# A change to a kernel

A Trainium2 kernel in raw Bass. Each change is traced through the code before it is run; then its result is given, and at the end why.

## The inputs

The reference program's inputs, by name, type and shape:

~~~text
x: float32 [8, 56, 256]
ctx_1024: float32 [8, 1500, 128]
mask_BxS2_bf1: bool [8, 1500]
L0_xattn_Wq: float32 [256, 2048]
L0_xattn_Wk: float32 [128, 2048]
L0_xattn_Wv: float32 [128, 2048]
L0_xattn_Wo: float32 [2048, 256]
L0_xattn_gq: float32 [128]
L0_xattn_gk: float32 [128]
L0_ffn_w_fc: float32 [1024, 256]
L0_ffn_w_proj: float32 [256, 1024]
L1_xattn_Wq: float32 [256, 2048]
L1_xattn_Wk: float32 [128, 1024]
L1_xattn_Wv: float32 [128, 1024]
L1_xattn_Wo: float32 [2048, 256]
L1_ffn_gate_w: float32 [8, 256]
L1_ffn_w_gate: float32 [8, 256, 176]
L1_ffn_w_up: float32 [8, 256, 176]
L1_ffn_w_down: float32 [8, 176, 256]
L1_ffn_sw_gate: float32 [256, 352]
L1_ffn_sw_up: float32 [256, 352]
L1_ffn_sw_down: float32 [352, 256]
~~~

## The kernel

This version passes the check below. Parts that the changes do not touch are left out, as marked.

~~~python
# ... lines 1 to 3 stand in the diff
ALU = mybir.AluOpType
ACT = mybir.ActivationFunctionType
AX = mybir.AxisListType
F32 = mybir.dt.float32
F16 = mybir.dt.float16
U8 = mybir.dt.uint8
B, SQ, DM = 8, 56, 256
SK, CD = 1500, 128
# ... lines 12 to 18 stand in the diff
HU = 8
QU = HU * SQ
QJ = QU // TP
NU = B * H // HU
SW = KT * QU
FF = 4 * DM
FO = FF // 128
E, EI = 8, 176
IT = 88
# ... lines 28 to 33 stand in the diff
        return
    eng.wait_ge(sem, value)
def build(nc, x, ctx, mask, Wq0, Wk0, Wv0, Wo0, gq, gk, w_fc, w_proj,
          Wq1, Wk1, Wv1, Wo1, gate_w, w_gate, w_up, w_down, sw_gate, sw_up, sw_down, out):
    with ExitStack() as st:
        def sb(name, shape, dt=F32):
            return st.enter_context(nc.sbuf_tensor(name, shape, dt))
        def ps(name, shape, dt=F32):
# ... lines 42 to 73 stand in the diff
        mv = sb("mv", [TP, NT, 2])
        lnv = sb("lnv", [TP, NT])
        lnr = sb("lnr", [TP, NT])
# ... lines 77 to 80 left out
        wsum = sb("wsum", [128, 2])
        gam = sb("gam", [128, 2])
        thr = sb("thr", [128, 2, 2])
        amx = sb("amx", [TP, NT])
# ... lines 85 to 90 stand in the diff
            return (0, 2)[u % 2] if l == 0 else u % 3
        wq_sb = S0[:, 0:KK * H * HD].rearrange("p (k n) -> p k n", k=KK)
        qn = S0[0:TP, 4096:5120]
# ... lines 94 to 108 left out
        wfc_sb = wbuf[:, 0:2048].rearrange("p (o d) -> p o d", o=FO)
        wpj_sb = wbuf[:, 2048:4096].rearrange("p (o d) -> p o d", o=KK)
        t_fc = wbuf[:, 4096:5120].bitcast(F16).rearrange("p (o d) -> p o d", o=FO)
# ... lines 112 to 118 stand in the diff
        zT = S1[:, 3584:3584 + 896].bitcast(F16).rearrange("p (l k t) -> p l k t", l=2, k=KK)
        hbuf = qk_flat.bitcast(F32)[0:TP, 0:NT * FF] \
# ... lines 121 to 134 left out
        rsm = moe[0:TP, 8532:8536]
# ... lines 136 to 142 stand in the diff
        pk = ps("pk", [128, 2, 1024])
        praw = ps("praw", [128, 2, 512])
        pA = ps("pA", [128, 512])
        pB = ps("pB", [128, 512])
# ... lines 147 to 152 stand in the diff
        ld_ctx = [sem(f"ld_ctx{b}") for b in range(B)]
# ... lines 154 to 156 left out
        idz, consts, chain, pchain = sem("idz"), sem("consts"), sem("chain"), sem("pchain")
# ... lines 158 to 163 stand in the diff
                                                                sem("qn_ready"), sem("qT_ps"), sem("qT_ready"))
        qk_ps, qk_hi, qk_lo = sem("qk_ps"), sem("qk_hi"), sem("qk_lo")
        k_ps, k_sq, k_red, k_var, k_rstd = sem("k_ps"), sem("k_sq"), sem("k_red"), sem("k_var"), sem("k_rstd")
        k_ln, k_r0, k_newton = sem("k_ln"), sem("k_r0"), sem("k_newton")
        mask_ready, mbias_ready, ctx_masked = sem("mask_ready"), sem("mbias_ready"), sem("ctx_masked")
        class Attn:
            def __init__(self, l):
                self.raw = sem(f"raw{l}")
                self.score = sem(f"score{l}")
                self.mstep = sem(f"mstep{l}")
                self.maccT = sem(f"maccT{l}")
                self.mcol = sem(f"mcol{l}")
                self.mbc = sem(f"mbc{l}")
# ... lines 177 to 186 stand in the diff
                self.y = sem(f"y{l}")
                self.x = sem(f"x{l}")
        at = [Attn(0), Attn(1)]
        wabs, wsum_ps, gam_ready, tern, ternT_ps, ternT = (sem("wabs"), sem("wsum_ps"), sem("gam_ready"),
# ... lines 191 to 194 left out
        gwT_ps, gwT_ready, lg_ps, lg_sub, lg_exp, comb_ready = (sem("gwT_ps"), sem("gwT_ready"), sem("lg_ps"),
# ... lines 196 to 202 stand in the diff
            xv = x.rearrange("b s d -> (b s) d").rearrange("(j p) d -> p j d", p=TP)
# ... lines 204 to 235 stand in the diff
                sp.dma_start(wg_sb[:, e], w_gate[e].rearrange("(k p) i -> p k i", p=128)).then_inc(ld_moe, 16)
                sp.dma_start(wu_sb[:, e], w_up[e].rearrange("(k p) i -> p k i", p=128)).then_inc(ld_moe, 16)
# ... lines 238 to 244 stand in the diff
            wait(sp, ye_used, NT * (E + 1))
            sp.dma_start(ov, x_sb[:, :, :]).then_inc(stored, 16)
            sp.wait_ge(stored, 16)
        @block.gpsimd
        def _(pool):
            pool.memset(ident[:, :], 0.0).then_inc(idz, 1)
            pool.memset(ident16[:, :], 0.0).then_inc(idz, 1)
            pool.wait_ge(idz, 2)
            for m in (ident, ident16):
# ... lines 254 to 261 stand in the diff
            ln_pow(0)
# ... lines 263 to 298 stand in the diff
            pool.affine_select(out=tri, in_=tri, compare_op=ALU.is_gt, fill=0.0, base=0,
                               pattern=[[1, E], [-1, E]], channel_multiplier=0).then_inc(tri_ready, 1)
            ln_pow(5)
        @block.tensor
        def _(pe):
            def transpose(out_, in_, idn):
                k = in_.shape[0]
                return pe.transpose(out_, in_, idn[0:k, 0:k])
            def stream_T(n, ready, count):
                wait(pe, ready, count)
                for k in range(KK):
# ... lines 310 to 316 stand in the diff
                for i in range(4):
                    h = 4 * q + i
                    mm = transpose(bank[q % 2][:, i * 128:(i + 1) * 128], wk_sb[:, h * 128:(h + 1) * 128], ident)
                mm.then_inc(wkT_ps, 1)
            def context_T(b):
                pe.wait_ge(ld_ctx[b], 16)
                for q in range(3):
# ... lines 324 to 330 stand in the diff
                for i in range(HU):
# ... lines 332 to 369 left out
            def keys(b, g, before=None):
                u = 2 * b + g
                for t in range(KT):
                    if before:
                        before(t)
                    wait(pe, k_sq, u * KT + t - 1)
                    for n in range(2):
                        o = pk[0:KP, t % 2, n * 512:(n + 1) * 512]
                        c0 = g * 1024 + n * 512
                        for i, (lc, lw) in enumerate(((0, 0), (0, 1), (1, 0))):
                            mm = pe.matmul(o, ctxT[:, lc, b, t, :], wk16[:, lw, c0:c0 + 512],
                                           start=(i == 0), stop=(i == 2))
                    mm.then_inc(k_ps, 1)
# ... lines 383 to 392 left out
            def max_T(l, u):
                a = at[l]
                pe.wait_ge(a.mstep, (KT - 1) * (u + 1))
                for j in range(QJ):
                    mm = transpose(pA[0:TP, j * KP:(j + 1) * KP], macc[:, j * TP:(j + 1) * TP], ident)
                mm.then_inc(a.maccT, 1)
            def max_spread(l, u):
# ... lines 400 to 456 stand in the diff
            with pe.Fori(1, B - 1) as b:
                for g in range(2):
                    step0(b, g, None)
# ... lines 460 to 468 stand in the diff
                pe.wait_ge(ld_wvo[l], 32)
                for h in range(H + 1):
# ... lines 471 to 477 left out
                    if h > 0:
# ... lines 479 to 485 left out
                        if h == H:
# ... lines 487 to 494 stand in the diff
            for q in range(8):
# ... lines 496 to 553 left out
                fold(1, g)
# ... lines 555 to 587 stand in the diff
                mm = transpose(pA[:, k * E:(k + 1) * E], gw_sb[:, k * 128:(k + 1) * 128], ident)
            mm.then_inc(gwT_ps, 1)
            pe.wait_ge(at[1].x, NT)
# ... lines 591 to 622 left out
        def _(act):
# ... lines 624 to 636 left out
            def fold_hi(l, g):
                for i in range(HU):
                    n = l * H + g * HU + i
                    act.wait_ge(qk_ps, n + 1)
                    act.activation(qk[:, :, g, 0, i * SQ:(i + 1) * SQ],
                                   fold_bank(l, n).rearrange("p (b q) -> p b q", b=B),
                                   ACT.Copy).then_inc(qk_hi, 1)
            for g in range(2):
                for j in range(NT):
                    i = g * NT + j
                    act.wait_ge(q_ps, i + 1)
# ... lines 648 to 653 stand in the diff
                        if g == 1 and j == 0 and n == 0:
                            act.wait_ge(qk_ps, HU)
                        pt = pA if n == 0 else pB
                        act.activation(qT[0][:, 4 * n:4 * n + 4, j * TP:(j + 1) * TP],
                                       pt[:, 0:4 * TP].rearrange("p (h t) -> p h t", h=4),
                                       ACT.Copy).then_inc(qT_ready, 1)
                if g == 0:
                    fold_hi(0, 0)
            def square(u, t):
# ... lines 663 to 680 stand in the diff
                act.wait_ge(k_ln, u + 1)
                act.activation(krstd[:, :, :], ktmp[:, :, :], ACT.Exp, scale=-0.5).then_inc(k_r0, 1)
            act.wait_ge(wkT_ps, 4)
            act.wait_ge(wk_lo, 1)
            for t in range(KT):
                square(0, t)
            key_r0(0)
# ... lines 688 to 702 stand in the diff
                step0(0, g, g)
            with act.Fori(1, B - 1) as b:
                for g in range(2):
                    step0(b, g, None)
# ... lines 707 to 716 stand in the diff
                    act.wait_ge(a.oT_ps, h + 1)
                    act.activation(oT[l][:, h % 2, :], praw[:, h % 2, 0:TOK], ACT.Copy).then_inc(a.oT, 1)
# ... lines 719 to 738 left out
            for g in range(2):
                for i in range(HU):
# ... lines 741 to 744 left out
                    act.activation(qT[1][:, i, :], bank[m % 2][:, 0:TOK], ACT.Copy).then_inc(qT_ready, 1)
                fold_hi(1, g)
            def step1(b, g, mb, slot, n):
# ... lines 748 to 775 stand in the diff
                act.activation(xnT[:, k, :], bank[2 + k][:, 0:TOK], ACT.Copy).then_inc(xnT_ready, 1)
            act.wait_ge(lg_sub, 1)
            act.activation(ex, lg, ACT.Exp).then_inc(lg_exp, 1)
# ... lines 779 to 783 left out
        def _(dve):
# ... lines 785 to 832 left out
            for g in range(2):
                for j in range(NT):
# ... lines 835 to 841 left out
                    dve.tensor_tensor(qn.rearrange("p (h d) -> p h d", h=HU),
                                      pk[0:TP, i % 2, :].rearrange("p (h d) -> p h d", h=HU),
                                      qrstd[:, :].unsqueeze(2).broadcast_to([TP, HU, HD]),
                                      ALU.mult).then_inc(qn_ready, 1)
                if g == 0:
                    fold_lo(0, 0)
# ... lines 848 to 854 stand in the diff
                dve.tensor_reduce(ssq[:, t, :], sq[0:KP, t % 2, :].rearrange("p (h d) -> p h d", h=HU),
                                  AX.X, ALU.add).then_inc(k_red, 1)
# ... lines 857 to 870 left out
            def max_col(l, u):
                a = at[l]
                dve.wait_ge(a.maccT, u + 1)
                dve.tensor_reduce(mcol[:, :], pA[0:TP, 0:QJ * KP].rearrange("p (j s) -> p j s", j=QJ), AX.X,
                                  ALU.max).then_inc(a.mcol, 1)
            def subtract(l, u, slot, c):
# ... lines 877 to 898 stand in the diff
                dve.scalar_tensor_tensor(out=t, in0=r0, scalar=-0.5, in1=r0, op0=ALU.mult,
                                         op1=ALU.mult).then_inc(k_newton, 1)
                dve.wait_ge(k_newton, 2 * u + 1)
                dve.tensor_tensor(t, t, v, ALU.mult).then_inc(k_newton, 1)
# ... lines 903 to 910 left out
            def step0(b, g, n):
                a, u = at[0], 2 * b + g
                s = tiles(slot_of(0, g)).rearrange("p t (h q) -> p t h q", h=HU)
                dve.wait_ge(k_rstd, u + 1)
# ... lines 915 to 927 stand in the diff
# ... lines 928 to 932 left out
                for t in range(m, KT):
# ... lines 934 to 942 stand in the diff
            with dve.Fori(1, B - 1) as b:
                for g in range(2):
# ... lines 945 to 952 stand in the diff
                    dve.tensor_tensor(x_sb[:, j, :], bank[j][0:TP, 0:DM], x_sb[:, j, :],
                                      ALU.add).then_inc(at[l].x, 1)
                dve.wait_ge(at[l].x, NT)
            dve.wait_ge(wsum_ps, 1)
# ... lines 957 to 1022 left out
            for q in range(2):
                dve.wait_ge(wkT_ps, 5 + q)
                dve.tensor_copy(wkT[1][:, 4 * q:4 * q + 4, :],
                                (pA if q == 0 else pB)[:, :].rearrange("p (h c) -> p h c", h=4)).then_inc(wkT_ready, 1)
            normalise(4, x_sb, xn, 1e-5, xn_ready)
            for g in range(2):
# ... lines 1029 to 1054 stand in the diff
            dve.tensor_copy(gwT, pA[:, 0:KK * E].rearrange("p (k e) -> p k e", k=KK)).then_inc(gwT_ready, 1)
# ... lines 1056 to 1058 left out
            dve.tensor_tensor(lg, pl, rmx.unsqueeze(2).broadcast_to([TP, NT, E]), ALU.subtract).then_inc(lg_sub, 1)
# ... lines 1060 to 1064 left out
            own = lg.unsqueeze(3).broadcast_to([TP, NT, E, E])
# ... lines 1066 to 1111 left out
~~~

## The check

Each version is built for the chip and then run in the instruction-level simulator with its race detector on. The run must end, and the outputs must be finite and agree with the reference within bounds. A version can fail by a data race, a semaphore race, a deadlock, NaN or inf, wrong values, a read of memory that it has not written, or a refusal by the build. The simulator fills memory that was never written with NaN and refuses most reads of bytes that still belong to an earlier tile. The race detector takes semaphore waits and drains, with what follows from them, as order. Queue order serves between TensorE's matmuls and transposes, except in the row-tile case below; on another engine it does not order a compute instruction's write after an earlier compute instruction's read, whatever the distance. It also counts as data races, when nothing orders them, two engines on one PSUM bank and 32-partition quadrant, reads included; two matmuls from different row tiles of one tiling mode into one bank and quadrant; and two Pool instructions in which different Q7 cores both read or both write the same 16 partitions, the cores being counted from each operand's start partition. A wait on an engine's compute instruction covers its earlier compute instructions. Most reads of SBUF or PSUM bytes last written under another tensor's name are refused, padding included.

## Change 1, to the kernel above

~~~diff
--- before.py
+++ after.py
@@ -1,3 +1,4 @@
+import math
 from contextlib import ExitStack
 import concourse.bass as bass
 from concourse import mybir
@@ -12,7 +13,6 @@
 H, HD = 16, 128
 KV1 = 8
 KP, KT = 125, 12
-CW = CD + 1
 NT, TP = 4, 112
 TOK = NT * TP
 KK = DM // 128
@@ -28,6 +28,10 @@
 NHT = E * EI // IT
 NST = 2 * EI // IT
 EXPG = 3
+NC = KT // EXPG
+CH = EXPG * QU
+NSC = 2
+SHIFT = 11 * math.log(2.0)
 NEG = -1.0e30
 def wait(eng, sem, value):
     if isinstance(value, int) and value <= 0:
@@ -42,32 +46,38 @@
             return st.enter_context(nc.psum_tensor(name, shape, dt))
         def sem(name):
             return st.enter_context(nc.semaphore(name))
-        ctx_flat = sb("ctx_sb", [128, B * KT * CW])[:, :]
-        ctx_sb = ctx_flat.rearrange("p (b t c) -> p b t c", b=B, t=KT)
+        ctx_flat = sb("ctx16", [128, B * 2 * KT * CD], F16)[:, :]
+        ctx16 = ctx_flat.rearrange("p (b l t c) -> p b l t c", b=B, l=2, t=KT)
         ctxT_flat = sb("ctxT", [128, 2 * B * KT * KP], F16)[:, :]
         ctxT = ctxT_flat.rearrange("p (l b t n) -> p l b t n", l=2, b=B, t=KT)
         S_flat = sb("S", [128, 2 * SW])[:, :]
         S = S_flat.rearrange("p (r n) -> p r n", r=2)
         qk_flat = sb("qk", [128, B * 2 * 2 * QU], F16)[:, :]
-        qk = qk_flat.rearrange("p (b g l n) -> p b g l n", b=B, g=2, l=2)
-        acT = qk_flat.bitcast(F32).rearrange("p (b g n) -> p b g n", b=B, g=2)
+        qk = qk_flat.rearrange("p (g b l n) -> p b g l n", b=B, g=2, l=2)
+        acT = qk_flat.bitcast(F32).rearrange("p (g b n) -> p b g n", b=B, g=2)
+        stage = qk_flat.bitcast(F32)[:, B * QU:B * QU + 2 * KT * CD].rearrange("p (r t c) -> p r t c", r=2, t=KT)
         wbuf = sb("wbuf", [128, 6144])
         x_sb = sb("x_sb", [TP, NT, DM])
-        xn = sb("xn", [TP, NT, DM])
+        xn_flat = sb("xn", [128, NT * DM])[:, :]
+        xn = xn_flat[0:TP].rearrange("p (j d) -> p j d", j=NT)
         xnT = sb("xnT", [128, KK, TOK])
         ident = sb("ident", [128, 128])
         ident16 = sb("ident16", [128, 128], F16)
+        ones = sb("ones", [128, 128])
+        ones16 = sb("ones16", [128, 128], F16)
         macc = sb("macc", [KP, QU])
         msp = sb("msp", [KP, QU])
         mcol = sb("mcol", [TP, QJ])
-        acn = xn[:, 0:2, :].rearrange("p j d -> p (j d)").rearrange("p (j c) -> p j c", c=CD)
-        rden = sb("rden", [TP, QJ])
-        ssq = sb("ssq", [KP, KT, HU])
-        krstd = sb("krstd", [KP, KT, HU])
-        ktmp = sb("ktmp", [KP, KT, HU])
+        dacc = xn_flat[0:KP, 0:QU]
+        rden = xn_flat[:, QU:2 * QU]
+        ssq, krstd, ktmp = [t.rearrange("p (t h) -> p t h", t=KT) for t in (
+            xnT[0:KP, :, :].rearrange("p k n -> p (k n)")[:, CH // 2:CH // 2 + KT * HU],
+            xnT[0:KP, :, :].rearrange("p k n -> p (k n)")[:, CH // 2 + KT * HU:CH // 2 + 2 * KT * HU],
+            wbuf[0:KP, SW + CH // 2:SW + CH // 2 + KT * HU])]
         mask_u8 = sb("mask_u8", [KP, B, KT], U8)
         mask_f = sb("mask_f", [KP, B, KT])
-        half_bias = sb("half_bias", [KP, B, KT])
+        half_bias = sb("half_bias", [KP, B + 3, KT])
+        shift = sb("shift", [128, 1])
         mbias = sb("mbias", [KP, 3, KT])
         mhalf = sb("mhalf", [128, 1])
         stats = sb("stats", [TP, NT, 2, 6])
@@ -85,6 +95,13 @@
         namx = sb("namx", [TP, NT])
         S0, S1 = S[:, 0, :], S[:, 1, :]
         slots = [S0, S1, wbuf[:, 0:SW]]
+        p_hi = [wbuf[0:KP, SW:SW + CH // 2].bitcast(F16).rearrange("p (t n) -> p t n", t=EXPG),
+                xnT[0:KP, :, :].rearrange("p k n -> p (k n)")[:, 0:CH // 2].bitcast(F16)
+                .rearrange("p (t n) -> p t n", t=EXPG)]
+        def chunk(slot, c):
+            return slots[slot][0:KP, c * CH:(c + 1) * CH].rearrange("p (t n) -> p t n", t=EXPG)
+        def p_lo(slot, c):
+            return slots[slot][0:KP, c * CH:c * CH + CH // 2].bitcast(F16).rearrange("p (t n) -> p t n", t=EXPG)
         def tiles(slot):
             return slots[slot][0:KP].rearrange("p (t n) -> p t n", t=KT)
         def slot_of(l, u):
@@ -112,7 +129,6 @@
         t_pj = wbuf[:, 5120:6144].bitcast(F16).rearrange("p (o d) -> p o d", o=KK)
         tneg = S0[:, 2944:3968].bitcast(F16)
         wabs_out = S0[:, 3968:4992].bitcast(F16)
-        ones = S0[:, 4992:5120]
         fcT = wbuf[:, 0:1024].bitcast(F16).rearrange("p (k n) -> p k n", k=KK)
         pjT = wbuf[:, 1024:2048].bitcast(F16).rearrange("p (o n) -> p o n", o=FO)
         hT16 = S1[:, 0:3584].bitcast(F16).rearrange("p (l o t) -> p l o t", l=2, o=FO)
@@ -136,7 +152,7 @@
         gt = moe[0:TP, 8600:8856].rearrange("p (j a b) -> p j a b", j=NT, a=E)
         eq = moe[0:TP, 8856:9112].rearrange("p (j a b) -> p j a b", j=NT, a=E)
         tri = moe[0:TP, 9112:9176].rearrange("p (a b) -> p a b", a=E)
-        wd_sb = ctx_flat[0:IT, 0:(NHT + NST) * DM] \
+        wd_sb = ctx_flat.bitcast(F32)[0:IT, 0:(NHT + NST) * DM] \
             .rearrange("p (n d) -> p n d", d=DM)
         hT = S_flat[0:IT, 0:(NHT + NST) * TOK] \
             .rearrange("p (n t) -> p n t", t=TOK)
@@ -147,6 +163,9 @@
         pA16 = pA[:, :].bitcast(F16)
         pB16 = pB[:, :].bitcast(F16)
         bank = [pk[:, 0, 0:512], pk[:, 0, 512:1024], pk[:, 1, 0:512], pk[:, 1, 512:1024]]
+        PV0, DEN0 = pB[:, 0:QU], pA[:, 0:QU]
+        def banks1(g):
+            return bank[g][:, 0:QU], bank[2 + g][:, 0:QU]
         def fold_bank(l, n):
             return (praw[:, n % 2, :] if l == 0 or n % 4 < 2 else (pA, pB)[n % 2][:, :])[:, 0:TOK]
         ld_x, ld_g, ld_wk, ld_wq, ld_mask = sem("ld_x"), sem("ld_g"), sem("ld_wk"), sem("ld_wq"), sem("ld_mask")
@@ -158,6 +177,7 @@
         ln_var, ln_rstd, xn_ready, xnT_ps, xnT_ready = (sem("ln_var"), sem("ln_rstd"), sem("xn_ready"),
                                                         sem("xnT_ps"), sem("xnT_ready"))
         ctxT_ps, ctxT_hi, ctxT_lo = sem("ctxT_ps"), sem("ctxT_hi"), sem("ctxT_lo")
+        ctx_hi, ctx_lo = sem("ctx_hi"), sem("ctx_lo")
         wk_hi, wk_lo, wkT_ps, wkT_ready, g_ready = (sem("wk_hi"), sem("wk_lo"), sem("wkT_ps"),
                                                     sem("wkT_ready"), sem("g_ready"))
         q_ps, q_sq, q_var, q_rstd, qn_ready, qT_ps, qT_ready = (sem("q_ps"), sem("q_sq"), sem("q_var"), sem("q_rstd"),
@@ -177,10 +197,11 @@
                 self.msp = sem(f"msp{l}")
                 self.sub = sem(f"sub{l}")
                 self.exp = sem(f"exp{l}")
+                self.hi = sem(f"hi{l}")
+                self.dsum = sem(f"dsum{l}")
+                self.lo = sem(f"lo{l}")
                 self.pv = sem(f"pv{l}")
                 self.rden = sem(f"rden{l}")
-                self.acn = sem(f"acn{l}")
-                self.acTps = sem(f"acTps{l}")
                 self.ac = sem(f"ac{l}")
                 self.oT_ps = sem(f"oT_ps{l}")
                 self.oT = sem(f"oT{l}")
@@ -196,7 +217,7 @@
             sem("lg_sub"), sem("lg_exp"), sem("comb_ready"))
         gu_ps, silu, moeh, ye_ps, ye_used, tri_ready = (sem("gu_ps"), sem("silu"), sem("moeh"), sem("ye_ps"),
                                                        sem("ye_used"), sem("tri_ready"))
-        ones_ready, stored = sem("ones_ready"), sem("stored")
+        stored = sem("stored")
         block = st.enter_context(nc.Block())
         @block.sync
         def _(sp):
@@ -204,32 +225,35 @@
             cv = ctx.rearrange("b (p t) c -> p b t c", t=KT)
             sp.dma_start(x_sb[:, :, :], xv).then_inc(ld_x, 16)
             sp.dma_start(wk_sb, Wk0).then_inc(ld_wk, 16)
-            sp.dma_start(ctx_sb[0:KP, 0, :, 0:CD], cv[:, 0]).then_inc(ld_ctx[0], 16)
+            sp.dma_start(stage[0:KP, 0], cv[:, 0]).then_inc(ld_ctx[0], 16)
             sp.dma_start(wq_sb, Wq0.rearrange("(k p) n -> p k n", p=128)).then_inc(ld_wq, 16)
             sp.dma_start(g2[:, 0:1], gq.rearrange("(d a) -> d a", a=1)).then_inc(ld_g, 16)
             sp.dma_start(g2[:, 1:2], gk.rearrange("(d a) -> d a", a=1)).then_inc(ld_g, 16)
-            for b in range(1, B):
-                sp.dma_start(ctx_sb[0:KP, b, :, 0:CD], cv[:, b]).then_inc(ld_ctx[b], 16)
+            sp.dma_start(stage[0:KP, 1], cv[:, 1]).then_inc(ld_ctx[1], 16)
             sp.dma_start(mask_u8[:, :, :], mask.rearrange("b (p t) -> p b t", t=KT)).then_inc(ld_mask, 16)
+            for b in range(2, B):
+                wait(sp, ctxT_ps, 3 * (b - 1))
+                wait(sp, ctx_lo, b - 1)
+                sp.dma_start(stage[0:KP, b % 2], cv[:, b]).then_inc(ld_ctx[b], 16)
             wait(sp, k_ps, NU * KT)
             wait(sp, k_red, NU * KT)
             sp.dma_start(wv_sb, Wv0.rearrange("c (h d) -> c h d", h=H)).then_inc(ld_wvo[0], 16)
             wo0_v = Wo0.rearrange("(h d) n -> d h n", h=H)
             sp.dma_start(wo_lo, wo0_v[:, 0:HU, :]).then_inc(ld_wvo[0], 16)
-            wait(sp, at[0].pv, 2 * (NU - 1))
+            wait(sp, at[0].pv, NC * (NU - 1))
             sp.dma_start(wo_hi[0], wo0_v[:, HU:H, :]).then_inc(ld_wo_hi[0], 16)
-            wait(sp, at[0].pv, 2 * NU)
+            wait(sp, at[0].pv, NC * NU)
             sp.dma_start(wfc_sb, w_fc.rearrange("(o p) d -> p o d", p=128)).then_inc(ld_ffn, 16)
             sp.dma_start(wpj_sb, w_proj.rearrange("(o p) d -> p o d", p=128)).then_inc(ld_ffn, 16)
             wait(sp, at[0].y, 1)
             wait(sp, tern, 2)
             sp.dma_start(wk1_sb, Wk1).then_inc(ld_wk1, 16)
             sp.dma_start(wq_sb, Wq1.rearrange("(k p) n -> p k n", p=128)).then_inc(ld_wq1, 16)
-            wait(sp, at[1].pv, 2 * (NU - 2))
+            wait(sp, at[1].pv, NC * (NU - 2))
             sp.dma_start(wv_sb[:, 0:KV1, :], Wv1.rearrange("c (h d) -> c h d", h=KV1)).then_inc(ld_wvo[1], 16)
             wo1_v = Wo1.rearrange("(h d) n -> d h n", h=H)
             sp.dma_start(wo_lo, wo1_v[:, 0:HU, :]).then_inc(ld_wvo[1], 16)
-            wait(sp, at[1].pv, 2 * (NU - 1))
+            wait(sp, at[1].pv, NC * (NU - 1))
             sp.dma_start(wo_hi[1], wo1_v[:, HU:H, :]).then_inc(ld_wo_hi[1], 16)
             wait(sp, at[1].raw, NU * KT)
             for e in range(E):
@@ -238,7 +262,7 @@
             sp.dma_start(sg_sb, sw_gate.rearrange("(k p) i -> p k i", p=128)).then_inc(ld_moe, 16)
             sp.dma_start(su_sb, sw_up.rearrange("(k p) i -> p k i", p=128)).then_inc(ld_moe, 16)
             sp.dma_start(gw_sb, gate_w).then_inc(ld_moe, 16)
-            wait(sp, at[1].pv, 2 * NU)
+            wait(sp, at[1].pv, NC * NU)
             sp.dma_start(wd_sb[:, 0:NHT, :], w_down.rearrange("e (a p) d -> p (e a) d", p=IT)).then_inc(ld_wd, 16)
             sp.dma_start(wd_sb[:, NHT:NHT + NST, :], sw_down.rearrange("(a p) d -> p a d", p=IT)).then_inc(ld_wd, 16)
             ov = out.rearrange("b s d -> (b s) d").rearrange("(j p) d -> p j d", p=TP)
@@ -254,8 +278,11 @@
                 pool.affine_select(out=m[:, :], in_=m[:, :], compare_op=ALU.not_equal, fill=1.0, base=0,
                                    pattern=[[-1, 128]], channel_multiplier=1).then_inc(consts, 1)
             pool.memset(mhalf[:, :], -0.5).then_inc(consts, 1)
-            pool.memset(ctx_sb[0:KP, :, :, CD:CW], 1.0).then_inc(consts, 1)
-            pool.wait_ge(consts, 4)
+            pool.memset(ones[:, :], 1.0).then_inc(consts, 1)
+            pool.memset(ones16[:, :], 1.0).then_inc(consts, 1)
+            pool.memset(shift[:, :], SHIFT).then_inc(consts, 1)
+            pool.memset(half_bias[:, B:B + 3, :], 0.0).then_inc(consts, 1)
+            pool.wait_ge(consts, 7)
             def ln_pow(n):
                 pool.wait_ge(ln_var, n + 1)
                 pool.tensor_tensor(lnr[:, :], lnv[:, :], mhalf[0:TP, :].broadcast_to([TP, NT]), ALU.pow).then_inc(ln_rstd, 1)
@@ -263,36 +290,79 @@
             for i in range(2 * NT):
                 pool.wait_ge(q_var, i + 1)
                 pool.tensor_tensor(qrstd[:, :], qvar[:, :], mhalf[0:TP, :].broadcast_to([TP, HU]), ALU.pow).then_inc(q_rstd, 1)
-            def subtract0(u, slot):
-                a = at[0]
-                pool.wait_ge(a.msp, u + 1)
-                for c in range(KT // EXPG):
-                    s = tiles(slot)[:, c * EXPG:(c + 1) * EXPG, :]
-                    pool.tensor_tensor(s, s, msp[:, :].unsqueeze(1).broadcast_to([KP, EXPG, QU]),
-                                       ALU.subtract).then_inc(a.sub, 1)
-            def batch1(b, mb, first):
-                if not first:
-                    pool.wait_ge(at[1].score, 2 * KT * (b - 2))
+                pool.wait_ge(ctx_hi, i + 1)
+                pool.tensor_tensor(ctx16[0:KP, i, 1], stage[0:KP, i % 2], ctx16[0:KP, i, 0],
+                                   ALU.subtract).then_inc(ctx_lo, 1)
+            def subtract0(u, slot, c):
+                pool.tensor_tensor(chunk(slot, c), chunk(slot, c),
+                                   msp[:, :].unsqueeze(1).broadcast_to([KP, EXPG, QU]),
+                                   ALU.subtract).then_inc(at[0].sub, 1)
+            def sum_weights(l, u, slot, c, first):
+                a, s = at[l], chunk(slot, c)
+                pool.wait_ge(a.exp, NC * u + c + 1)
+                steps = (NSC * EXPG - 1) * u
+                for t in range(EXPG):
+                    i = c * EXPG + t
+                    if i == 0:
+                        continue
+                    if i == 1:
+                        if not first:
+                            pool.wait_ge(a.pv, NC * u - (0 if l == 0 else NC - 1 - NSC))
+                    else:
+                        pool.wait_ge(a.dsum, steps + i - 1)
+                    pool.tensor_tensor(dacc, s[:, 0, :] if i == 1 else dacc, s[:, t, :], ALU.add).then_inc(a.dsum, 1)
+            def low_halves(l, u, slot, c):
+                a = at[l]
+                pool.wait_ge(a.hi, NC * u + c + 1)
+                if c < NSC:
+                    pool.wait_ge(a.dsum, (NSC * EXPG - 1) * u + c * EXPG + EXPG - 1)
+                pool.tensor_tensor(p_lo(slot, c), chunk(slot, c), p_hi[c % 2], ALU.subtract).then_inc(a.lo, 1)
+            def unit0(u, slot, first):
+                pool.wait_ge(at[0].msp, u + 1)
+                subtract0(u, slot, 0)
+                for c in range(NC):
+                    if c + 1 < NC:
+                        subtract0(u, slot, c + 1)
+                    if c < NSC:
+                        sum_weights(0, u, slot, c, first)
+                    low_halves(0, u, slot, c)
+            for g in range(2):
+                unit0(g, slot_of(0, g), g == 0)
+            with pool.Fori(1, B) as b:
+                for g in range(2):
+                    unit0(2 * b + g, slot_of(0, g), False)
+            pool.wait_ge(at[0].pv, NC * NU)
+            pool.wait_ge(mask_ready, 2)
+            def mask_context(b):
+                for l in range(2):
+                    pool.tensor_tensor(ctx16[0:KP, b, l], ctx16[0:KP, b, l],
+                                       mask_f[:, b, :].unsqueeze(2).broadcast_to([KP, KT, CD]),
+                                       ALU.mult).then_inc(ctx_masked, 1)
+            with pool.Fori(0, 5) as b:
+                mask_context(b)
+            for n in range(1, 5):
+                ln_pow(n)
+            with pool.Fori(5, B) as b:
+                mask_context(b)
+            def mask_bias(b, mb):
                 pool.tensor_tensor(mbias[:, mb, :], half_bias[:, b, :], half_bias[:, b, :],
                                    ALU.add).then_inc(mbias_ready, 1)
-                pool.tensor_tensor(ctx_sb[0:KP, b, :, :], ctx_sb[0:KP, b, :, :],
-                                   mask_f[:, b, :].unsqueeze(2).broadcast_to([KP, KT, CW]),
-                                   ALU.mult).then_inc(ctx_masked, 1)
-            for g in range(2):
-                subtract0(g, slot_of(0, g))
-            with pool.Fori(1, B) as b:
-                for g in range(2):
-                    subtract0(2 * b + g, slot_of(0, g))
-            wait(pool, at[0].pv, 2 * (NU - 1))
-            pool.memset(ones, 1.0).then_inc(ones_ready, 1)
-            for n in range(1, 5):
-                ln_pow(n)
-            pool.wait_ge(mask_ready, 2)
-            for b in range(2):
-                batch1(b, b, True)
+            def unit1(b, g, mb, slot, first=False):
+                u = 2 * b + g
+                for c in range(NC):
+                    if c < NSC:
+                        sum_weights(1, u, slot, c, first)
+                    low_halves(1, u, slot, c)
+                if g == 1:
+                    pool.wait_ge(at[1].score, KT * (u + 1))
+                    mask_bias(b + 3, mb)
+            for b in range(3):
+                mask_bias(b, b)
+            for u in range(4):
+                unit1(u // 2, u % 2, u // 2, slot_of(1, u), u == 0)
             with pool.Fori(0, 2) as i:
-                for k in range(3):
-                    batch1(3 * i + 2 + k, (2 + k) % 3, False)
+                for k in range(6):
+                    unit1(3 * i + 2 + k // 2, k % 2, (2 + k // 2) % 3, slot_of(1, 4 + k))
             pool.wait_ge(at[1].raw, NU * KT)
             pool.memset(tri, 1.0).then_inc(pchain, 1)
             pool.wait_ge(pchain, 1)
@@ -310,7 +380,7 @@
                     for j in range(NT):
                         mm = transpose(bank[2 + k][:, j * TP:(j + 1) * TP], xn[:, j, k * 128:(k + 1) * 128], ident)
                     mm.then_inc(xnT_ps, 1)
-            pe.wait_ge(consts, 4)
+            pe.wait_ge(consts, 7)
             pe.wait_ge(ld_wk, 16)
             for q in range(4):
                 wait(pe, wkT_ready, q - 1)
@@ -324,7 +394,7 @@
                     n = 3 * b + q
                     wait(pe, ctxT_lo, n - 1)
                     for i in range(4):
-                        mm = transpose(praw[:, n % 2, i * KP:(i + 1) * KP], ctx_sb[0:KP, b, 4 * q + i, 0:CD], ident)
+                        mm = transpose(praw[:, n % 2, i * KP:(i + 1) * KP], stage[0:KP, b % 2, 4 * q + i, :], ident)
                     mm.then_inc(ctxT_ps, 1)
             stream_T(0, xn_ready, NT)
             def fold(l, g):
@@ -400,57 +470,70 @@
                 a = at[l]
                 pe.wait_ge(a.mcol, u + 1)
                 for j in range(QJ):
-                    mm = pe.transpose(pA[0:KP, j * TP:(j + 1) * TP], mcol[:, j:j + 1].broadcast_to([TP, KP]),
+                    mm = pe.transpose((pA, pB)[l][0:KP, j * TP:(j + 1) * TP], mcol[:, j:j + 1].broadcast_to([TP, KP]),
                                       ident[0:TP, 0:TP])
                 mm.then_inc(a.mbc, 1)
-            def attend(l, b, g, slot, outs, between=None):
+            def weights(l, slot, c, den, stop):
+                for t in range(EXPG):
+                    pe.matmul(den, ones16[0:KP, :], p_hi[c % 2][:, t, :], start=False, stop=False)
+                    mm = pe.matmul(den, ones16[0:KP, :], p_lo(slot, c)[:, t, :], start=False,
+                                   stop=stop and t == EXPG - 1)
+                return mm
+            def attend(l, b, g, slot, c, pv, den, last=False):
                 a, u = at[l], 2 * b + g
-                s = tiles(slot)
-                for c in range(2):
-                    if l == 0 and c == 0:
-                        wait(pe, a.msp, u + 1)
-                    if l == 0 and c == 1:
-                        wait(pe, a.ac, u)
-                    if l == 1:
-                        wait(pe, a.acn, 2 * u + c - 1)
-                    for j in range(2):
-                        for t in range(KT):
-                            if c == 0 and j == 0 and t % EXPG == 0:
-                                pe.wait_ge(a.exp, u * (KT // EXPG) + t // EXPG + 1)
-                            q = 2 * c + j
-                            mm = pe.matmul(outs[c][0:TP, j * CW:(j + 1) * CW], s[:, t, q * TP:(q + 1) * TP],
-                                           ctx_sb[0:KP, b, t, :], start=(t == 0), stop=(t == KT - 1))
-                    mm.then_inc(a.pv, 1)
-                    if c == 0 and between:
-                        between()
-            def attended_T(l, u):
-                a = at[l]
-                pe.wait_ge(a.acn, 2 * u + 2)
-                wait(pe, a.ac, u)
-                for j in range(QJ):
-                    mm = transpose(pB[:, j * TP:(j + 1) * TP], acn[:, j, :], ident)
-                mm.then_inc(a.acTps, 1)
+                if c == 0:
+                    wait(pe, a.ac, u - l)
+                pe.wait_ge(a.hi, NC * u + c + 1)
+                for t in range(EXPG):
+                    for lc in range(2):
+                        pe.matmul(pv, ctx16[0:KP, b, lc, EXPG * c + t, :], p_hi[c % 2][:, t, :],
+                                  start=(c == 0 and t == 0 and lc == 0), stop=False)
+                pe.wait_ge(a.lo, NC * u + c + 1)
+                for t in range(EXPG):
+                    mm = pe.matmul(pv, ctx16[0:KP, b, 0, EXPG * c + t, :], p_lo(slot, c)[:, t, :],
+                                   start=False, stop=(c == NC - 1 and t == EXPG - 1))
+                if c == (NC - 1 if l == 0 else NSC):
+                    if l == 0:
+                        wait(pe, a.msp, (NU if last else u + 2))
+                    pe.wait_ge(a.dsum, (NSC * EXPG - 1) * (u + 1))
+                    pe.matmul(den, ones[0:KP, :], dacc, start=True, stop=False)
+                if l == 1 and c >= NSC:
+                    mm = weights(l, slot, c, den, c == NC - 1)
+                if l == 0 and c == NC - 1:
+                    for d in range(NSC, NC):
+                        mm = weights(l, slot, d, den, d == NC - 1)
+                mm.then_inc(a.pv, 1)
             pe.wait_ge(wk_lo, 1)
             pe.wait_ge(qn_ready, 2 * NT)
             keys(0, 0)
             pe.wait_ge(qT_ready, 4 * NT)
             fold(0, 1)
             pe.wait_ge(qk_lo, H)
+            pe.wait_ge(ctx_lo, B)
+            def own(b):
+                return b if isinstance(b, int) else pe.snap(b, min_val=0, max_val=B - 1)
             def step0(b, g, n):
                 u = 2 * b + g
+                bp, gp = (own(b), 0) if g == 1 else (own(b - 1), 1)
                 def in_scores(t):
                     if t == 3 and n != 0:
                         max_spread(0, u - 1)
-                    if t == 8 and n not in (0, 1):
-                        attended_T(0, u - 2)
+                    if t == 7 and n not in (0, 1):
+                        attend(0, own(b - 1), g, slot_of(0, g), NC - 1, PV0, DEN0)
+                def in_keys(t):
+                    if t in (4, 9) and n != 0:
+                        attend(0, bp, gp, slot_of(0, gp), t // 5, PV0, DEN0)
                 scores(0, b, g, in_scores)
                 if n != -1:
                     bn, gn = (b, 1) if g == 0 else (b + 1, 0)
-                    keys(bn, gn)
+                    keys(own(bn), gn, in_keys)
+                else:
+                    in_keys(4)
+                    in_keys(9)
                 if n != 0:
-                    bp, gp = (b, 0) if g == 1 else (b - 1, 1)
-                    attend(0, bp, gp, slot_of(0, gp), (pA, pB))
-                    pe.wait_ge(at[0].acn, 2 * u - 1)
+                    attend(0, bp, gp, slot_of(0, gp), 2, PV0, DEN0)
+                    if n != 1:
+                        pe.wait_ge(at[0].rden, u - 1)
                 max_T(0, u)
             for g in range(2):
                 step0(0, g, g)
@@ -460,9 +543,11 @@
             step0(B - 1, 0, None)
             step0(B - 1, 1, -1)
             max_spread(0, NU - 1)
-            attended_T(0, NU - 2)
-            attend(0, B - 1, 1, slot_of(0, 1), (pA, pB))
-            attended_T(0, NU - 1)
+            attend(0, B - 1, 0, slot_of(0, 0), NC - 1, PV0, DEN0)
+            for c in range(NC):
+                if c == NC - 1:
+                    pe.wait_ge(at[0].rden, NU - 1)
+                attend(0, B - 1, 1, slot_of(0, 1), c, PV0, DEN0, last=True)
             def project(l):
                 a = at[l]
                 pe.wait_ge(a.ac, NU)
@@ -487,8 +572,7 @@
                             mm.then_inc(a.y, 1)
                     if l == 0 and h == HU:
                         pe.wait_ge(wabs, 2)
-                        pe.wait_ge(ones_ready, 1)
-                        pe.matmul(pA[:, 0:2], ones, wsum[:, :], start=True, stop=True).then_inc(wsum_ps, 1)
+                        pe.matmul(pA[:, 0:2], ones[:, :], wsum[:, :], start=True, stop=True).then_inc(wsum_ps, 1)
             project(0)
             pe.wait_ge(gam_ready, 1)
             pe.wait_ge(tern, 2)
@@ -555,33 +639,32 @@
             pe.wait_ge(qk_lo, 2 * H)
             def step1(b, g, slot, n):
                 u = 2 * b + g
+                ba = b - 1 if n < 9 else own(b - 1)
                 def in_scores(t):
-                    if t == 3 and n >= 1:
+                    if t == 2 and n >= 1:
+                        max_T(1, u - 1)
+                    if t == 5 and n >= 1:
+                        if n >= 2:
+                            pe.wait_ge(at[1].sub, NC * (u - 1))
                         max_spread(1, u - 1)
-                    if t == 8 and n >= 3:
-                        attended_T(1, u - 3)
+                    if t > 0 and t % EXPG == 0 and n >= 2:
+                        attend(1, ba, g, (slot + 1) % 3, t // EXPG - 1, *banks1(g))
                 scores(1, b, g, in_scores)
-                def between():
-                    if n >= 1:
-                        pe.wait_ge(at[1].sub, 4 * u)
-                    max_T(1, u)
                 if n >= 2:
-                    pe.wait_ge(ctx_masked, b)
-                    attend(1, b - 1, g, (slot + 1) % 3, (bank[0], bank[1]), between)
-                else:
-                    between()
+                    attend(1, ba, g, (slot + 1) % 3, NC - 1, *banks1(g))
             for u in range(4):
                 step1(u // 2, u % 2, slot_of(1, u), u)
             with pe.Fori(0, 2) as i:
                 for k in range(6):
                     step1(3 * i + 2 + k // 2, k % 2, slot_of(1, 4 + k), 9)
-            max_spread(1, NU - 1)
-            attended_T(1, NU - 3)
-            pe.wait_ge(ctx_masked, B)
-            attend(1, B - 1, 0, slot_of(1, NU - 2), (bank[0], bank[1]))
-            attended_T(1, NU - 2)
-            attend(1, B - 1, 1, slot_of(1, NU - 1), (bank[0], bank[1]))
-            attended_T(1, NU - 1)
+            max_T(1, NU - 1)
+            for c in range(NC):
+                attend(1, B - 1, 0, slot_of(1, NU - 2), c, *banks1(0))
+                if c == 0:
+                    pe.wait_ge(at[1].sub, NC * (NU - 1))
+                    max_spread(1, NU - 1)
+            for c in range(NC):
+                attend(1, B - 1, 1, slot_of(1, NU - 1), c, *banks1(1))
             project(1)
             pe.wait_ge(ld_moe, 16 * (2 * E + 3))
             for k in range(KK):
@@ -648,6 +731,7 @@
                     wait(act, q_var, i)
                     act.activation(qsq, pk[0:TP, i % 2, :], ACT.Square).then_inc(q_sq, 1)
                     context_hi(i)
+                    act.activation(ctx16[0:KP, i, 0], stage[0:KP, i % 2], ACT.Copy).then_inc(ctx_hi, 1)
                     for n in range(2):
                         m = 2 * i + n
                         act.wait_ge(qT_ps, m + 1)
@@ -663,18 +747,17 @@
                 act.wait_ge(k_ps, u * KT + t + 1)
                 wait(act, k_red, u * KT + t - 1)
                 act.activation(sq[0:KP, t % 2, :], pk[0:KP, t % 2, :], ACT.Square).then_inc(k_sq, 1)
-            def exps(l, u, slot, c):
+            def exps(l, u, slot, c, first=False):
                 a = at[l]
-                act.wait_ge(a.sub, u * (KT // EXPG) + c + 1)
-                s = slots[slot][0:KP, c * EXPG * QU:(c + 1) * EXPG * QU]
-                act.activation(s, s, ACT.Exp).then_inc(a.exp, 1)
+                act.wait_ge(a.sub, u * NC + c + 1)
+                act.activation(chunk(slot, c), chunk(slot, c), ACT.Exp, bias=shift[0:KP, :]).then_inc(a.exp, 1)
+                if not first or c > 1:
+                    act.wait_ge(a.pv, NC * u + (max(0, c - 1) if l == 0 else c - 1))
+                act.wait_ge(a.exp, u * NC + c + 1)
+                act.activation(p_hi[c % 2], chunk(slot, c), ACT.Copy).then_inc(a.hi, 1)
             def copy_max(u):
                 act.wait_ge(at[0].mbc, u + 1)
                 act.activation(msp[:, :], pA[0:KP, 0:QU], ACT.Copy).then_inc(at[0].msp, 1)
-            def store_ac(l, b, g):
-                a, u = at[l], 2 * b + g
-                act.wait_ge(a.acTps, u + 1)
-                act.activation(acT[:, b, g, :], pB[:, 0:QU], ACT.Copy).then_inc(a.ac, 1)
             def key_r0(u):
                 act.wait_ge(k_var, u + 1)
                 act.activation(ktmp[:, :, :], ssq[:, :, :], ACT.Ln).then_inc(k_ln, 1)
@@ -688,15 +771,17 @@
             fold_hi(0, 1)
             def step0(b, g, n):
                 u = 2 * b + g
+                def exps0(c):
+                    if n != 0:
+                        exps(0, u - 1, slot_of(0, 1 - g), c, n == 1)
                 if n != 0:
                     copy_max(u - 1)
-                if n not in (0, 1):
-                    store_ac(0, b - 1, g)
+                exps0(0)
                 for t in range(KT):
                     if n != -1:
                         square(u + 1, t)
-                    if n != 0 and t % 3 == 2:
-                        exps(0, u - 1, slot_of(0, 1 - g), t // 3)
+                    if t in (1, 6, 10):
+                        exps0((1, 6, 10).index(t) + 1)
                 if n != -1:
                     key_r0(u + 1)
             for g in range(2):
@@ -707,10 +792,8 @@
             step0(B - 1, 0, None)
             step0(B - 1, 1, -1)
             copy_max(NU - 1)
-            store_ac(0, B - 1, 0)
-            for c in range(KT // EXPG):
+            for c in range(NC):
                 exps(0, NU - 1, slot_of(0, 1), c)
-            store_ac(0, B - 1, 1)
             def project(l):
                 a = at[l]
                 for h in range(H):
@@ -748,28 +831,27 @@
                 a, u = at[1], 2 * b + g
                 if g == 0:
                     act.wait_ge(mbias_ready, b + 1)
-                if n >= 3:
-                    act.wait_ge(a.pv, 2 * (u - 2))
                 for t in range(KT):
+                    if n >= 3 and t % EXPG == 0:
+                        act.wait_ge(a.pv, NC * (u - 3) + t // EXPG + 1)
                     act.wait_ge(a.raw, u * KT + t + 1)
                     act.activation(tiles(slot)[:, t, :], praw[0:KP, t % 2, 0:QU], ACT.Identity,
                                    bias=mbias[:, mb, t:t + 1], scale=float(HD) ** -0.5).then_inc(a.score, 1)
-                if n >= 3:
-                    bp, gp = (b - 1, 0) if g == 1 else (b - 2, 1)
-                    store_ac(1, bp, gp)
-                if n >= 1:
-                    for c in range(KT // EXPG):
-                        exps(1, u - 1, (slot + 2) % 3, c)
+                    if t % EXPG == EXPG - 1:
+                        c = t // EXPG
+                        if c < NC - 1 and n >= 2:
+                            exps(1, u - 2, (slot + 1) % 3, c + 1, n == 2)
+                        if c == NC - 1 and n >= 1:
+                            exps(1, u - 1, (slot + 2) % 3, 0, n == 1)
             for u in range(4):
                 step1(u // 2, u % 2, u // 2, slot_of(1, u), u)
             with act.Fori(0, 2) as i:
                 for k in range(6):
                     step1(3 * i + 2 + k // 2, k % 2, (2 + k // 2) % 3, slot_of(1, 4 + k), 9)
-            store_ac(1, B - 2, 1)
-            for c in range(KT // EXPG):
+            for c in range(1, NC):
+                exps(1, NU - 2, slot_of(1, NU - 2), c)
+            for c in range(NC):
                 exps(1, NU - 1, slot_of(1, NU - 1), c)
-            store_ac(1, B - 1, 0)
-            store_ac(1, B - 1, 1)
             project(1)
             for k in range(KK):
                 act.wait_ge(xnT_ps, 3 * KK + k + 1)
@@ -848,7 +930,7 @@
             dve.wait_ge(ld_mask, 16)
             dve.tensor_copy(mask_f[:, :, :], mask_u8[:, :, :]).then_inc(mask_ready, 1)
             dve.wait_ge(mask_ready, 1)
-            dve.tensor_scalar(half_bias[:, :, :], mask_f[:, :, :], -NEG / 2, NEG / 2, ALU.mult,
+            dve.tensor_scalar(half_bias[:, 0:B, :], mask_f[:, :, :], -NEG / 2, NEG / 2, ALU.mult,
                               ALU.add).then_inc(mask_ready, 1)
             def key_sum(u, t):
                 dve.wait_ge(k_sq, u * KT + t + 1)
@@ -877,22 +959,15 @@
                 a = at[l]
                 if c == 0:
                     dve.wait_ge(a.mbc, u + 1)
-                s = tiles(slot)[:, c * EXPG:(c + 1) * EXPG, :]
-                dve.tensor_tensor(s, s, pA[0:KP, 0:QU].unsqueeze(1).broadcast_to([KP, EXPG, QU]),
+                s = chunk(slot, c)
+                dve.tensor_tensor(s, s, pB[0:KP, 0:QU].unsqueeze(1).broadcast_to([KP, EXPG, QU]),
                                   ALU.subtract).then_inc(a.sub, 1)
-            def finish(l, u, outs, c):
-                a = at[l]
-                dve.wait_ge(a.pv, 2 * u + c + 1)
-                v = outs[c][0:TP, 0:2 * CW].rearrange("p (j c) -> p j c", j=2)
-                if c == 0:
-                    wait(dve, a.acTps, u)
-                r = rden[:, 2 * c:2 * c + 2]
-                dve.tensor_scalar(r, v[:, :, CD], 1e-30, None, ALU.max).then_inc(a.rden, 1)
-                dve.wait_ge(a.rden, 4 * u + 2 * c + 1)
-                dve.reciprocal(r, r).then_inc(a.rden, 1)
-                dve.wait_ge(a.rden, 4 * u + 2 * c + 2)
-                dve.tensor_tensor(acn[:, 2 * c:2 * c + 2, :], v[:, :, 0:CD],
-                                  r.unsqueeze(2).broadcast_to([TP, 2, CD]), ALU.mult).then_inc(a.acn, 1)
+            def finish(l, b, g, pv, den):
+                a, u = at[l], 2 * b + g
+                dve.wait_ge(a.pv, NC * (u + 1))
+                dve.reciprocal(rden, den).then_inc(a.rden, 1)
+                dve.wait_ge(a.rden, u + 1)
+                dve.tensor_tensor(acT[:, b, g, :], pv, rden, ALU.mult).then_inc(a.ac, 1)
             def key_newton(u):
                 r0, t, v = krstd[:, :, :], ktmp[:, :, :], ssq[:, :, :]
                 dve.wait_ge(k_r0, u + 1)
@@ -915,13 +990,15 @@
                 if n == 0:
                     dve.wait_ge(qT_ps, 4 * NT)
                     dve.wait_ge(qk_ps, H)
-                if n not in (0, 1):
-                    dve.wait_ge(a.pv, 2 * (u - 1))
                 for t in range(KT):
+                    if n not in (0, 1) and t % EXPG == 0 and t // EXPG < NC - 1:
+                        dve.wait_ge(a.pv, NC * (u - 2) + (t // EXPG + 1 if t // EXPG < NSC else NC))
                     dve.wait_ge(a.raw, u * KT + t + 1)
                     dve.tensor_tensor(s[:, t, :, :], praw[0:KP, t % 2, 0:QU].rearrange("p (h q) -> p h q", h=HU),
                                       krstd[:, t, :].unsqueeze(2).broadcast_to([KP, HU, SQ]),
                                       ALU.mult).then_inc(a.score, 1)
+                if n not in (0, 1):
+                    finish(0, b - 1, g, PV0, DEN0)
                 m = 1
                 if n != -1:
                     for t in range(KT):
@@ -934,9 +1011,6 @@
                     max_step(0, u, slot_of(0, g), t)
                 if n != -1:
                     key_newton(u + 1)
-                if n != 0:
-                    finish(0, u - 1, (pA, pB), 0)
-                    finish(0, u - 1, (pA, pB), 1)
                 max_col(0, u)
             for g in range(2):
                 step0(0, g, g)
@@ -945,8 +1019,8 @@
                     step0(b, g, None)
             step0(B - 1, 0, None)
             step0(B - 1, 1, -1)
-            for c in range(2):
-                finish(0, NU - 1, (pA, pB), c)
+            for g in range(2):
+                finish(0, B - 1, g, PV0, DEN0)
             def residual(l):
                 dve.wait_ge(at[l].y, 1)
                 for j in range(NT):
@@ -1029,26 +1103,29 @@
                 fold_lo(1, g)
             def step1(b, g, slot, n):
                 u = 2 * b + g
-                subs = list(range(KT // EXPG)) if n >= 1 else []
+                if n >= 2:
+                    subtract(1, u - 2, (slot + 1) % 3, NC - 1)
+                if n >= 1:
+                    max_col(1, u - 1)
                 for t in range(1, KT):
                     max_step(1, u, slot, t)
-                    if t >= 4 and t % 2 == 0 and subs:
-                        subtract(1, u - 1, (slot + 2) % 3, subs.pop(0))
-                if n >= 2:
-                    finish(1, u - 2, (bank[0], bank[1]), 0)
-                max_col(1, u)
-                if n >= 2:
-                    finish(1, u - 2, (bank[0], bank[1]), 1)
+                    if t == 2 and n >= 3:
+                        bf, gf = (b - 1, 0) if g == 1 else (b - 2, 1)
+                        finish(1, bf, gf, *banks1(gf))
+                    if t in (4, 7, 10) and n >= 1:
+                        subtract(1, u - 1, (slot + 2) % 3, t // EXPG - 1)
             for u in range(4):
                 step1(u // 2, u % 2, slot_of(1, u), u)
             with dve.Fori(0, 2) as i:
                 for k in range(6):
                     step1(3 * i + 2 + k // 2, k % 2, slot_of(1, 4 + k), 9)
-            for c in range(KT // EXPG):
+            subtract(1, NU - 2, slot_of(1, NU - 2), NC - 1)
+            max_col(1, NU - 1)
+            finish(1, B - 2, 1, *banks1(1))
+            for c in range(NC):
                 subtract(1, NU - 1, slot_of(1, NU - 1), c)
-            for u in (NU - 2, NU - 1):
-                for c in range(2):
-                    finish(1, u, (bank[0], bank[1]), c)
+            for g in range(2):
+                finish(1, B - 1, g, *banks1(g))
             residual(1)
             normalise(5, x_sb, xn, 1e-5, xn_ready)
             dve.wait_ge(gwT_ps, 1)
~~~

### Trace

1. Hunks in the diff's order.
- Constants: `CW` goes; `NC=4`, `CH=1344`, `NSC=2`, `SHIFT` arrive.
- Buffers: `ctx16` (f16 high/low), `qk` becomes g-major, `stage` is laid over `qk_flat`, `dacc` and `rden` over `xn`, `ssq`/`krstd` over `xnT`, `ktmp` over `wbuf`; `ones`, `ones16`, `shift` are new, and `half_bias` grows.
- `p_hi`, `chunk`, `p_lo`; `wd_sb` bitcast; PSUM names `PV0` (pB), `DEN0` (pA), `banks1`.
- Semaphores `ctx_hi`, `ctx_lo`, `hi`, `dsum`, `lo` are added; `acn`, `acTps`, `ones_ready` go.
- SP: context loads pass through two stage slots; `pv` thresholds become multiples of NC.
- Pool: constants, context low halves, weight sums, low halves of weights, masking, mask bias.
- PE: context transposes from `stage`, new `attend`, step0, step1 and tails.
- ACT: context high halves, exps with bias, p_hi copies.
- DVE: `finish` from transposed sums, and subtract from pB.

2. Does space still fit? `ctx16` takes 8·2·12·128·2 = 49152 bytes against the former 8·12·129·4 = 49536. Three 384-byte statistics buffers become views, as does the 16-byte `rden`. Additions are 512 + 256 + 144 + 4 bytes. The net is −384 −1152 −16 +916 = −636 bytes, so the total falls.

3. Are the view bounds legal? `stage` covers f32 columns 8·448 = 3584 to 3584+3072 = 6656 of 7168. `p_hi[0]` is wbuf 5376..6048 and `ktmp` is 6048..6144, the exact end. `p_hi[1]` is xnT 0..672, `ssq` 672..768, `krstd` 768..864 of 896. `dacc` is xn 0..448 and `rden` 448..896 of 1024. `wd_sb` needs (16+4)·256 = 5120 f32, and ctx16 holds 12288. All lie inside.

4. Are the stage slots refilled safely? For b=2 SP waits `ctxT_ps` ≥ 3 and `ctx_lo` ≥ 1: the transposes of context 0 are finished, and Pool's subtraction, which itself waits `ctx_hi` ≥ 1, has read slot 0. For b=7 the waits are 18 and 6, covering b=5, the previous user of slot 1. The reload is ordered. Whether `context_T` can block before the q work that raises `q_var` turns on omitted lines.

5. Who next overwrites `stage` after its last use? With g-major order, g=0 of qk fills f16 columns 0..7168, which is f32 0..3584, below stage. `fold_hi(0, 0)` therefore does not touch it. The g=1 half starts at f32 3584, where stage starts. `fold_hi(0, 1)` on ACT and the low fold for g=1 on DVE write it.

6. Which bytes meet? Context 7 uses slot 1: f32 3584+1536 = 5120 to 6656, f16 10240 to 13312. For g=1, batch b has its high part at f16 7168+896b to +448. Batch 4 gives 10752..11200, batch 5 gives 11648..12096, batch 6 gives 12544..12992. All are inside slot 1, on partitions 0..124 too. `fold_hi` writes `qk[:, :, g, 0, ...]`, so each of its eight activations spans all batches.

7. What reads slot 1 last? Pool at i=7 runs `pool.wait_ge(q_var, 8)`, the power that raises `q_rstd` to 8, `pool.wait_ge(ctx_hi, 8)`, then `tensor_tensor(ctx16[0:KP, 7, 1], stage[0:KP, 1], ...)`, which raises `ctx_lo` to 8. A wait on `q_rstd` 8 covers the i=6 subtraction, as it precedes, but not the i=7 one, which follows.

8. Does anything order that read before `fold_hi(0, 1)`? ACT after its g loop waits `wkT_ps` 4 and `wk_lo` 1, runs `square(0, t)` on `k_ps` and `k_red`, `key_r0(0)` on `k_var`, and then `fold_hi(0, 1)` on `qk_ps` 9 to 16. These printed lines are contiguous. Increments of `qk_ps` come from PE's `fold(0, 1)`, which follows `wk_lo`, `qn_ready` 8, `keys(0, 0)` and `qT_ready` 16. The `qn_ready` chain reaches Pool only through `q_rstd` 8. `qT_ready` comes from ACT itself, and `ctx_hi` is ACT's own increment, going to Pool rather than back.

9. Could an omitted line supply the edge? `ctx_lo` is new in this diff, so unchanged lines cannot wait on it. Its waits are SP's `b - 1` (at most 6) and PE's `pe.wait_ge(ctx_lo, B)`. The latter stands after `fold(0, 1)` and after `pe.wait_ge(qk_lo, H)`, so both g=1 folds have already been issued and written. Pool's whole queue is printed here: its next instruction after the i=7 subtraction is `subtract0`, waiting `msp` 1, which arises only from the first unit's maximum, after the scores. No later Pool increment can stand in. The Pool read and the ACT write are unordered. In time the read probably finishes long before, as twelve key tiles lie between, but distance is not an edge.

10. Is the PE reader of slot 1 covered? Transposes raise `ctxT_ps` and ACT's `context_hi` body is omitted. It concerns another reader and does not alter step 9.

11. Does layer 1 read masked context properly? PE no longer waits on `ctx_masked`. Batches 0 to 4 are masked before `ln_pow(4)`, whose `ln_rstd` feeds the layer 1 queries. Batches 5 to 7 are masked before any `at[1].lo` increment on Pool, and PE has waited for several of those before unit 10. That closes.

12. Is denominator accumulation sound? For l=0 the `ones`·`dacc` matmul with `start=True` comes at c=3, followed by d=2 and 3 with `start=False`. For l=1 the start comes at c=2, then weights for c=2 and c=3. DEN0 shares pA with `mbc`; at c=3 PE waits `msp` u+2, so ACT has copied the later maximum out. `dsum` makes 2·3−1 = 5 steps per unit, and the threshold 5(u+1) agrees.

13. Does p_hi rotation hold? At l=0, c=2 of unit u waits `pv` 4u+1, so chunk 0's high half was consumed. Chunks 2 and 3 remain for the denominator; chunk 0 of the next unit waits `pv` 4(u+1), and chunk 1 also does. That holds.

14. Weighing: space, bounds, counts and accumulation starts hold where printed. What remains is an order missing on every schedule, between Pool's last read of `stage[0:KP, 1]` and the ACT write of qk g=1. Since the values would probably be right by timing, the detector is expected to be the first to object, early in the run, before any attention. The forecast is a data race in SBUF.

Verdict before the run: it fails with a data race (chance of passing: 10 in 100).

### Result

The version failed with a data race.

~~~text
RaceCondition: Single-core race (core 0)
WRITE(qk) without proper synchronization with prior op READ(qk) which is Pool instruction #31, but this WRITE is only synchronized with Pool instructions through #30.
Prior Instruction I-172 :  PL TensorTensor wait:S[ctx_hi]>=8 out=[dt.float16@ctx16_set+23040:[[24576, 125], [1, 1536]]] in=[dt.float32@qk_set+5120:[[7168, 125], [1, 1536]], dt.float16@ctx16_set+21504:[[24576, 125], [1, 1536]]] op=AluOpType.subtract  update:S[ctx_lo]++1
Current Instruction I-6414 : ACT Activation wait:S[qk_ps]>=9 out=[dt.float16@qk_set+7168:[[14336, 128], [896, 8], [1, 56]]] in=[dt.float32@praw_set:[[1024, 128], [1, 448]], 0, 1, 0] func=ActivationFunctionType.Copy  update:S[qk_hi]++1
~~~

## Trying a fix

Steps 5 to 9 found it: Pool #31 is the `ctx_lo` 8 subtraction reading `stage[0:KP, 1]` from `qk_set+5120`; ACT's write at `qk_set+7168` waits only `qk_ps` 9, which covers Pool through #30. `fold_hi(0, 1)` needs `ctx_lo` ≥ B first.

~~~diff
--- before.py
+++ after.py
@@ -769,4 +769,5 @@
                 square(0, t)
             key_r0(0)
+            act.wait_ge(ctx_lo, B)
             fold_hi(0, 1)
             def step0(b, g, n):
~~~

The wait puts all eight Pool subtractions before any g=1 high fold; the low fold likely follows through `qk_hi`. No cycle arises: Pool's eighth step needs only `q_var` 8 and `ctx_hi` 8, both fed by work ahead of the wait. No count or space changes. The remaining risk is a second fault hidden behind this early stop, in the new attention pipeline, its snapped registers or its buffer views, though the printed thresholds agree. Chance of passing: 72 in 100.

The patched version failed with a data race.

~~~text
RaceCondition: Single-core race (core 0)
WRITE(xn) without proper synchronization with prior op READ(xn) which is DVE instruction #1172, but this WRITE is only synchronized with DVE instructions through #1171.
Prior Instruction I-9828 : DVE TensorTensor wait:S[rden1]>=14 out=[dt.float32@qk_set+6272:[[7168, 128], [1, 448]]] in=[dt.float32@pk_set+512:[[2048, 128], [1, 448]], dt.float32@xn_set+448:[[1024, 128], [1, 448]]] op=AluOpType.mult  update:S[ac1]++1
Current Instruction I-9835 : DVE Reciprocal wait:S[pv1]>=60 out=[dt.float32@xn_set+448:[[1024, 128], [1, 448]]] in=[dt.float32@pk_set+1024:[[2048, 128], [1, 448]]]  update:S[rden1]++1
~~~

### A second try, on top of the first

The first fault is gone and another that it hid now shows. I-9828 is `finish(1, B - 2, 1, ...)`, u = 13: DVE #1172 waits `rden1` 14 and reads `rden` at `xn_set+448`. I-9835 is the reciprocal of u = 14 at `pv1` 4·15 = 60, rewriting `rden`. Only four subtractions stand between. PE's `wait(pe, a.ac, u - l)` gives that `pv1` just `ac1` 13, while the read raises `ac1` to 14. Layer 0 passes, since l = 0 makes PE wait for `ac` u. The change's single `rden` buffer in `finish`, with no wait for its last reader, set it off; the u = 15 call repeats the slip. The reciprocal must follow `ac` ≥ u. A wait in `finish` serves every call; tightening PE's wait would undo the alternation of `banks1`.

~~~diff
--- before.py
+++ after.py
@@ -967,4 +967,5 @@
                 a, u = at[l], 2 * b + g
                 dve.wait_ge(a.pv, NC * (u + 1))
+                wait(dve, a.ac, u)
                 dve.reciprocal(rden, den).then_inc(a.rden, 1)
                 dve.wait_ge(a.rden, u + 1)
~~~

Each reciprocal now waits until the previous product, which raises `ac` to u, has read `rden`. That product precedes it on DVE, so no deadlock arises, and layer 1's u = 0 is skipped by the helper. Both remaining tail calls are covered. Counts and space stay as they are. Nearly all of layer 1 had run, so what remains uncertain is the last projection and expert part, plus the final comparison of values after the f16 splitting. Chance of passing: 80 in 100.

The patched version passed the check.

The run confirms both waits together; neither was tested alone to a pass, and the patched version was not run on a chip. The patch cures both faults and keeps the whole change. It gives up any overlap of the g=1 high folds with Pool's last subtraction, and of one unit's reciprocal with the previous product. That the low fold follows through `qk_hi` was a guess at left-out lines. By reading, moving the printed `pe.wait_ge(ctx_lo, B)` ahead of PE's `fold(0, 1)` would also order the high folds, since `qk_ps` 9 would then carry it; that was not run. The second try speaks of the change's single `rden` buffer, but `rden` was reused from unit to unit before the change as well; what the change took away is the wait. The first try's "the printed thresholds agree" missed that the `ac` threshold of layer 1 leaves the previous product uncovered.

## Why change 1 failed

The deciding rule is the checker's: two engines' accesses to the same SBUF bytes, at least one of them a write, need a semaphore path, and a path from an increment issued just before the read does not cover the read. Before the change each context had its own part of `ctx_sb`, so no fold wrote over one. The second fault falls under the check's rule that, outside TensorE, queue order does not put a compute instruction's write after an earlier compute instruction's read. In `finish`, the removed `wait(dve, a.acTps, u)` had supplied that order, since PE raised `acTps` only after waiting for both `acn` increments of the unit.

The Trainium skill's architecture page calls unsynced concurrent access to the same memory a real hazard, so a chip is exposed to the Pool and ACT pair too. Twelve key tiles lie between, so the read likely finishes first there; not run. The two `rden` accesses are both DVE instructions in one in-order queue with four subtractions between, so the second wait is there for the check's rule; the runs do not show that a chip would go wrong without it.

The trace in hindsight. The forecast was right, and by the real cause. Steps 5 to 9 decided it, and the first message settles step 9.

Step 14 is false in "What remains is an order missing" as a single fault: the run with only the first wait added stopped at a second race, on `rden` between units 13 and 14 in layer 1's tail. Unit 15 has the same form, since PE's wait asks only `ac` 14 while unit 14's product raises it to 15. The patched version has `wait(dve, a.ac, u)` in every call. The trace examined where `rden` lies and never when it is rewritten.

Steps 4 and 10 left omitted lines open.

To carry over. When a staging buffer is laid over a later output, list every reader of each slot's last contents and find, for each first overwriter, a wait that reaches, directly or through other engines, that reader's own increment or, for a compute reader, one on a later compute instruction or drain of its engine (on the reader's own engine an explicit drain serves too); an increment issued just before the read does not cover it. Do the same for a scratch buffer that successive units reuse, in the tail as well as in the loop.
